# A change to a kernel

A Trainium2 kernel in Tile for eight cores. Each change is traced through the code before it is run; then its result is given, and at the end why.

## The inputs

From the reference program:

~~~python
kernel_name = 'mk_conv_preact_d2_conv_nhwc384_e00607'
def setup_float32(seed: int = 0):
    np.random.seed(seed)
    _w = jnp.asarray
    def _rec_inputs():
        import jax
        import jax.numpy as jnp
        _gk = jax.random.key(0)
        x = -0.000357 + 1 * jax.random.normal(jax.random.fold_in(_gk, 1), (16, 56, 56, 384), jnp.float32)
        return x
    x = _rec_inputs()
    def _L0_conv_setup():
        import math
        import jax, jax.numpy as jnp
        import numpy as np
        WINDOW = 7
        N_HEAD = 12
        DIM_HEAD = 32
        DIM = 384
        SHIFT = True
        BATCH, H, W = (16, 56, 56)
        def _create_mask(ws, d, upper_lower, left_right):
            m = np.zeros((ws * ws, ws * ws), dtype=np.float32)
            if upper_lower:
                m[-d * ws:, :-d * ws] = 1
                m[:-d * ws, -d * ws:] = 1
            if left_right:
                m = m.reshape(ws, ws, ws, ws)
                m[:, -d:, :, :-d] = float('-inf')
                m[:, :-d, :, -d:] = float('-inf')
                m = m.reshape(ws * ws, ws * ws)
            return m
        _D = WINDOW // 2
        UL_MASK = jnp.asarray(_create_mask(WINDOW, _D, True, False) > 0)
        LR_MASK = jnp.asarray(_create_mask(WINDOW, _D, False, True) > 0)
        def _pos_index():
            idx = np.stack(np.meshgrid(np.arange(WINDOW), np.arange(WINDOW), indexing='ij'), -1).reshape(-1, 2)
            dist = idx[None, :, :] - idx[:, None, :] + (WINDOW - 1)
            return jnp.asarray(dist[..., 0] * (2 * WINDOW - 1) + dist[..., 1])
        POS = _pos_index()
        key = jax.random.key(0)
        k1, k2, k3, k4, k5 = jax.random.split(key, 5)
        scale = 1.0 / math.sqrt(DIM)
        return {'x': jax.random.normal(k1, (BATCH, H, W, DIM), dtype=jnp.float32), 'w_qkv': jax.random.normal(k2, (3 * N_HEAD * DIM_HEAD, DIM), dtype=jnp.float32) * scale, 'w_out': jax.random.normal(k3, (DIM, N_HEAD * DIM_HEAD), dtype=jnp.float32) * scale, 'b_out': jax.random.normal(k4, (DIM,), dtype=jnp.float32) * 0.01, 'rel_pos_table': jax.random.normal(k5, ((2 * WINDOW - 1) ** 2, N_HEAD), dtype=jnp.float32) * 0.02}
    _L0_conv_all = _L0_conv_setup()
    _L0_conv_in = {k: v for k, v in _L0_conv_all.items() if k in ('w_qkv', 'w_out', 'b_out', 'rel_pos_table', )}
    del _L0_conv_all
    def _L1_conv_setup():
        import jax, jax.numpy as jnp
        import numpy as np
        from jax import lax
        key = jax.random.key(0)
        k1, k2 = jax.random.split(key)
        x = jax.random.normal(k1, (16, 112, 112, 384), dtype=jnp.float32)
        w = jax.random.normal(k2, (3, 3, 384, 1), dtype=jnp.float32)
        return {'x': x, 'w': w}
    _L1_conv_all = _L1_conv_setup()
    _L1_conv_in = {k: v for k, v in _L1_conv_all.items() if k in ('w', )}
    del _L1_conv_all
    return {
        "x": x,
        "L0_conv_w_qkv": _L0_conv_in["w_qkv"],
        "L0_conv_w_out": _L0_conv_in["w_out"],
        "L0_conv_b_out": _L0_conv_in["b_out"],
        "L0_conv_rel_pos_table": _L0_conv_in["rel_pos_table"],
        "L1_conv_w": _L1_conv_in["w"],
    }
def setup_inputs():
    return {k: jnp.asarray(v).astype(jnp.bfloat16) for k, v in setup_float32(0).items()}
~~~

## The kernel

This version passes the check below. Lines that stand in the diff are not repeated here, as marked.

~~~python
import concourse.bass as bass
import concourse.tile as tile
from concourse import mybir
from concourse.libnrt import (
    PhysicalAddress,
    get_dma_mask_from_physical,
    logical_to_physical_core_id,
)
BF = mybir.dt.bfloat16
F32 = mybir.dt.float32
ALU = mybir.AluOpType
ACTF = mybir.ActivationFunctionType
AX = mybir.AxisListType
ENG = mybir.EngineType
C = 384
HW = 56
NT = HW * HW
NW = 8
WS = 7
ROWN = WS * HW
PADW = HW + 2
NTILE = 26
NPOS = NTILE * 128
PIECES = [(0, 7), (7, 14), (14, 20), (20, 26)]
def rows_done(tiles):
    return min(HW, (tiles * 128 + 2) // PADW)
def input_shard_spec():
    return {"x": (("core_a", "core_b", "hbm"), None, None, None)}
def kernel(tc, ins, outs):
    nc = tc.nc
    _Kernel(tc, nc, ins, outs).run()
def _ap(base, offset, free):
    return bass.AP(base.tensor, base.offset + offset, [list(base.ap[0])] + [list(f) for f in free])
class _Kernel:
    def __init__(self, tc, nc, ins, outs):
        self.tc, self.nc, self.ins, self.out = tc, nc, ins, outs[0]
        self.n_img = ins["x"].shape[0]
    def run(self):
        tc, nc = self.tc, self.nc
        from contextlib import ExitStack
        with ExitStack() as st:
            pool = lambda name, bufs, **k: st.enter_context(tc.tile_pool(name=name, bufs=bufs, **k))
            self.const = pool("const", 1)
            self.big = pool("big", 1)
            self.xtp = pool("xtp", 3)
            self.small = pool("small", 2)
            self.psum = pool("psum", 2, space=bass.MemoryType.PSUM)
            self.land = [
# ... lines 49 to 60 stand in the diff
                shared_outs=lands,
# ... lines 62 to 111 stand in the diff
        nc.gpsimd.memset(self.gt[:], 1.0)
        for sgn, base in ((1, 0), (-1, 11)):
            nc.gpsimd.affine_select(
                out=self.g[:], in_=self.g[:], compare_op=ALU.is_ge, fill=0.0, base=base,
                pattern=[[128 * sgn, 3], [-12 * sgn, 32]], channel_multiplier=sgn,
            )
            nc.gpsimd.affine_select(
# ... lines 119 to 223 stand in the diff
                        xt[:, t, c * 128 : c * 128 + 128],
                        self.ident[0:112, 0:112],
                    )
# ... lines 227 to 233 stand in the diff
        nc, small = self.nc, self.small
        mv = small.tile([128, 3, 2], F32, name="mv")
        for c in range(3):
            nc.vector.bn_aggr(mv[:, c, :], stats[:, c].rearrange("p a b -> p (a b)"))
# ... lines 238 to 244 stand in the diff
        nc.vector.tensor_copy(gs[:, 0:2], gp[:])
# ... lines 246 to 371 stand in the diff
                for ca, cb, dc in ((0, 53, 3), (53, 56, 0)):
                    yv = self.rows(xy, o, dr, dr + b - a, dc, dc + cb - ca)
# ... lines 374 to 407 stand in the diff
        sem = cc.sems[i * len(PIECES) + k]
        ra, rb = rows_done(t0), rows_done(t1)
        mine = lambda s: land[s, t0:t1, :, :].rearrange("t p c -> p t c")
        for arm in tc.SwitchCoreId([ENG.Pool, ENG.SP], n=128):
            rank = arm.logical % 8
            first = arm.logical - rank
            phys0 = logical_to_physical_core_id(first, arm.node_id_4)
            if rank:
                pa = PhysicalAddress.from_phys(phys0, node_id=arm.node_id_4)
                cc.remote_dma(
                    mine(rank),
                    osb[:, 0 : t1 - t0, :],
                    remote_sem=sem,
                    pid=pa.pnc,
                    routing_id=pa.rid,
                    dma_engine_mask=get_dma_mask_from_physical(arm.pa.phys, phys0),
                )
            else:
                total = sum(
                    get_dma_mask_from_physical(
                        logical_to_physical_core_id(first + s, arm.node_id_4), phys0
                    ).bit_count()
                    for s in range(1, 8)
                )
                if i == 0 and k == 0:
                    cc.wait_entry_barrier(synchronizes=[t[:] for t in self.land])
                nc.sync.dma_start(out=mine(0), in_=osb[:, 0 : t1 - t0, :])
                cc.wait_inc(sem, total, acquire=[land[s, t0:t1] for s in range(1, 8)])
                for s in range(8):
                    src = land[s, :, :, :].rearrange("t p c -> (t p) c")[ra * PADW : rb * PADW, :]
                    nc.sync.dma_start(
                        out=self.out[self.n_img * s + i, ra:rb, :, :],
                        in_=src.rearrange("(r w) c -> r w c", w=PADW)[:, 0:HW, :],
                    )
~~~

## The check

Each version is built for the chip and then run in the instruction-level simulator with its race detector on. The run must end, and the outputs must be finite and agree with the reference within bounds. A version can fail by a data race, a semaphore race, a deadlock, NaN or inf, wrong values, a read of memory that it has not written, or a refusal by the build. The simulator fills memory that was never written with NaN and refuses most reads of bytes that still belong to an earlier tile. Tile gives a tile its slot at its first write; tiles of one tag take their slots in the order in which the code first writes them, while other ready work may be reordered; a deadlock over slots is found when the kernel is built.

## Change 1, to the kernel above

~~~diff
--- before.py
+++ after.py
@@ -49,12 +49,19 @@
                 nc.dram_tensor(f"land_{i}", [8, NTILE, 128, C], BF) for i in range(self.n_img)
             ]
             lands = [t[:] for t in self.land]
-            self.buffers()
-            self.consts()
-            xr = [None] * self.n_img
-            xr[0] = self.load_x(0)
+            self.ident = self.const.tile([128, 128], BF, name="ident")
+            self.make_ident(self.ident[:], 128)
+            xt = self.fetch_x(0)
             with tc.tile_pool(name="stage", bufs=1) as self.stage:
+                self.fetch_weights()
+                self.groups()
+                self.image_buffers(0)
+                sc0 = self.load_x(0, xt)
+                self.row_buffers()
                 self.weights()
+                self.expbias()
+                self.conv_weights()
+            self.image_buffers(1)
             self.work = pool("work", 3, reuse_waits="tile")
             with tc.collective(
                 replica_groups=[list(range(8))],
@@ -62,50 +69,96 @@
                 sems=len(lands) * len(PIECES),
             ) as cc:
                 self.cc = cc
-                for i in range(self.n_img):
-                    xn = self.norm1(xr[i])
-                    if i + 1 < self.n_img:
-                        xr[i + 1] = self.load_x(i + 1)
-                    for wr in range(NW):
-                        self.attention_row(xr[i][0], xn, wr)
-                    self.conv(i, xr[i][0])
-    def buffers(self):
-        nc = self.nc
-        big = self.big
-        self.kbd = []
-        self.vbd = []
+                sc1 = None
+                self.norm1(0, sc0, 0)
+                for wr in range(NW):
+                    if wr + 1 < NW:
+                        self.norm1(0, sc0, wr + 1)
+                    if wr == 1:
+                        xt = self.fetch_x(1)
+                    if wr == 3:
+                        sc1 = self.load_x(1, xt)
+                    self.attention_row(0, wr)
+                    if wr >= 5:
+                        self.norm1(1, sc1, wr - 5)
+                sc = self.stats2(0)
+                for wr in range(NW):
+                    if wr + 3 < NW:
+                        self.norm1(1, sc1, wr + 3)
+                    self.attention_row(1, wr)
+                    if wr == 0:
+                        self.norm2(0, sc)
+                    else:
+                        self.conv_tiles(0, 4 * wr - 4, min(4 * wr, NTILE))
+                sc = self.stats2(1)
+                self.norm2(1, sc)
+                self.conv_tiles(1, 0, NTILE)
+    def image_buffers(self, i):
+        nc, big = self.nc, self.big
+        if i == 0:
+            self.xy, self.xn, self.yn = [], [], []
+        t = big.tile([128, 3, NPOS], BF, name=f"xy{i}")
+        for c in range(3):
+            nc.gpsimd.memset(t[:, c, 0 : HW * PADW].rearrange("p (r w) -> p r w", w=PADW)[:, :, HW:PADW], 0.0)
+            nc.gpsimd.memset(t[:, c, HW * PADW :], 0.0)
+        self.xy.append(t)
+        rows = []
+        for wr in range(NW if i == 0 else 0):
+            xn = big.tile([128, 3, 8, 8, 8], BF, name=f"xn{wr}")
+            nc.vector.memset(xn[:, :, :, 7, :], 0.0)
+            nc.vector.memset(xn[:, :, :, 0:7, 7], 0.0)
+            rows.append(xn)
+        self.xn.append(rows if i == 0 else self.xn[0])
+        t = big.tile([128, 3, NPOS + 2 * PADW + 2], BF, name=f"yn{i}")
+        for c in range(3):
+            nc.gpsimd.memset(t[:, c, 0:PADW], 0.0)
+            nc.gpsimd.memset(t[:, c, (HW + 1) * PADW :], 0.0)
+            mid = t[:, c, PADW : (HW + 1) * PADW].rearrange("p (r w) -> p r w", w=PADW)
+            nc.gpsimd.memset(mid[:, :, 0:1], 0.0)
+            nc.gpsimd.memset(mid[:, :, PADW - 1 : PADW], 0.0)
+        self.yn.append(t)
+        if i == 0:
+            self.rec = []
+        self.rec.append(big.tile([128, NW, 4, 12], F32, name=f"rec{i}"))
+    def row_buffers(self):
+        nc, big = self.nc, self.big
+        self.kst, self.qbd, self.vbd, self.p = [], [], [], []
         for s in range(2):
-            kb = big.tile([128, 3, 8, 2, 128], BF, name=f"kbd{s}")
-            nc.gpsimd.memset(kb[:], 0.0)
-            self.kbd.append(kb)
-            vb = big.tile([128, 8, 6, 128], BF, name=f"vbd{s}")
-            nc.gpsimd.memset(vb[:], 0.0)
-            self.vbd.append(vb)
-        self.kst = []
-        for s in range(3):
-            ks = big.tile([128, 8, 64], BF, name=f"kst{s}")
-            nc.gpsimd.memset(ks[:], 0.0)
-            self.kst.append(ks)
-        self.kst_i = 0
-        self.xn = big.tile([128, 3, 64, 8, 8], BF, name="xn")
-        nc.gpsimd.memset(self.xn[:], 0.0)
-        self.yn = big.tile([128, 3, NPOS + 2 * PADW + 2], BF, name="yn")
-        nc.gpsimd.memset(self.yn[:], 0.0)
-        self.xy = []
-        for i in range(self.n_img):
-            t = big.tile([128, 3, NPOS], BF, name=f"xy{i}")
-            nc.gpsimd.memset(t[:], 0.0)
-            self.xy.append(t)
+            kt, qt = [], []
+            for o in range(3):
+                t = big.tile([128, 8, 8, 8], BF, name=f"kst{s}_{o}")
+                nc.vector.memset(t[:, :, 7, :], 0.0)
+                nc.vector.memset(t[:, :, 0:7, 7], 0.0)
+                kt.append(t)
+                t = big.tile([128, 8, 4, 49], BF, name=f"qbd{s}_{o}")
+                (nc.vector if s == 0 else nc.gpsimd).memset(t[:], 0.0)
+                qt.append(t)
+            self.kst.append(kt)
+            self.qbd.append(qt)
+            vt = []
+            for wp in range(4):
+                t = big.tile([128, 2, 12, 33], BF, name=f"vbd{s}_{wp}")
+                for h in range(2):
+                    nc.gpsimd.memset(t[64 * h : 64 * h + 64, 1 - h], 0.0)
+                    nc.gpsimd.memset(t[64 * h : 64 * h + 64, h, :, 32:33], 1.0)
+                vt.append(t)
+            self.vbd.append(vt)
+            pt = []
+            for k in range(6):
+                t = big.tile([128, 408], BF, name=f"p{s}_{k}")
+                nc.gpsimd.memset(t[:, 392:], 1.0)
+                pt.append(t)
+            self.p.append(pt)
     def make_ident(self, t, n):
         nc = self.nc
         nc.gpsimd.memset(t, 1.0)
         nc.gpsimd.affine_select(
             out=t, in_=t, compare_op=ALU.is_equal, fill=0.0, base=0, pattern=[[-1, n]], channel_multiplier=1
         )
-    def consts(self):
+    def groups(self):
         nc, const = self.nc, self.const
-        self.ident = const.tile([128, 128], BF, name="ident")
-        self.make_ident(self.ident[:], 128)
+        self.mhalf = const.tile([32, 1], F32, name="mhalf")
+        nc.gpsimd.memset(self.mhalf[:], -0.5)
         self.g = const.tile([128, 3, 32], F32, name="g")
         nc.gpsimd.memset(self.g[:], 1.0 / 12.0)
         self.gt = const.tile([32, 3, 128], F32, name="gt")
@@ -119,105 +172,111 @@
                 out=self.gt[:], in_=self.gt[:], compare_op=ALU.is_ge, fill=0.0, base=base,
                 pattern=[[128 * sgn, 3], [sgn, 128]], channel_multiplier=-12 * sgn,
             )
+    def fetch_weights(self):
+        nc, stage = self.nc, self.stage
+        ins = self.ins
+        self.wq = []
+        src = ins["L0_conv_w_qkv"][:, :].rearrange("(k o p) c -> p k o c", p=128, o=3)
+        for k in (1, 0, 2):
+            t = stage.tile([128, 3, C], BF, name=f"wq{k}")
+            nc.scalar.dma_start(out=t[:], in_=src[:, k])
+            self.wq.append((k, t))
+        self.traw = stage.tile([49, 8, 8, 12], BF, name="traw")
+        nc.vector.memset(self.traw[:], 0.0)
+        tab = ins["L0_conv_rel_pos_table"][:, :]
+        for a in range(7):
+            src = bass.AP(tab.tensor, tab.offset + a * 13 * 12, [[12, 7], [156, 7], [1, 84]])
+            nc.scalar.dma_start(
+                out=self.traw[7 * a : 7 * a + 7, 0:7, 0:7, :].rearrange("p a b h -> p a (b h)"), in_=src
+            )
+        self.wo = stage.tile([128, 3, C], BF, name="wo")
+        nc.scalar.dma_start(out=self.wo[:], in_=ins["L0_conv_w_out"][:, :].rearrange("(o p) c -> p o c", p=128))
+        self.bo = stage.tile([128, 3], BF, name="bo")
+        nc.scalar.dma_start(out=self.bo[:], in_=ins["L0_conv_b_out"][:].rearrange("(c p) -> p c", p=128))
+        self.cw = stage.tile([128, 3, 9], BF, name="cw")
+        wsrc = ins["L1_conv_w"][:, :, :, :].rearrange("a b (c p) o -> p c (a b o)", p=128)
+        for c in range(3):
+            nc.scalar.dma_start(out=self.cw[:, c, :], in_=wsrc[:, c, :])
     def weights(self):
+        nc, const = self.nc, self.const
+        self.wqt = [const.tile([128, 3, C], BF, name=f"wqt{k}") for k in range(3)]
+        self.wot = const.tile([128, 3, C], BF, name="wot")
+        for src, dst in [(t, self.wqt[k]) for k, t in self.wq] + [(self.wo, self.wot)]:
+            for c in range(3):
+                ps = self.psum.tile([128, 384], BF, name="tp", tag="tp", bufs=2)
+                for q in range(3):
+                    nc.tensor.transpose(ps[:, q * 128 : q * 128 + 128], src[:, q, c * 128 : c * 128 + 128], self.ident[:])
+                nc.vector.tensor_copy(dst[:, c, :], ps[:])
+        self.bout = const.tile([128, 3], F32, name="bout")
+        nc.vector.tensor_copy(self.bout[:], self.bo[:])
+    def conv_weights(self):
         nc, const, stage = self.nc, self.const, self.stage
-        idt = self.ident
-        rev = const.tile([49, 49], BF, name="rev")
+        sg = stage.tile([128, 3, 9], F32, name="sg")
+        sn = stage.tile([128, 3, 9], F32, name="sn")
+        nc.vector.tensor_scalar(sg[:], self.cw[:], 0.0, None, op0=ALU.is_gt)
+        nc.vector.tensor_scalar(sn[:], self.cw[:], 0.0, None, op0=ALU.is_lt)
+        nc.vector.tensor_tensor(sg[:], sg[:], sn[:], op=ALU.subtract)
+        self.dg = const.tile([128, 3, 9, 128], BF, name="dg")
+        for c in range(3):
+            for t in range(9):
+                nc.gpsimd.tensor_scalar(self.dg[:, c, t, :], self.ident[:], sg[:, c, t : t + 1], None, op0=ALU.mult)
+    def expbias(self):
+        nc, const, stage = self.nc, self.const, self.stage
+        rev = stage.tile([49, 49], BF, name="rev")
         nc.gpsimd.memset(rev[:], 1.0)
         nc.gpsimd.affine_select(
             out=rev[:], in_=rev[:], compare_op=ALU.is_equal, fill=0.0, base=-48, pattern=[[1, 49]], channel_multiplier=1
         )
-        wq = stage.tile([128, 9, C], BF, name="wq")
-        nc.scalar.dma_start(out=wq[:], in_=self.ins["L0_conv_w_qkv"][:, :].rearrange("(o p) c -> p o c", p=128))
-        wo = stage.tile([128, 3, C], BF, name="wo")
-        nc.scalar.dma_start(out=wo[:], in_=self.ins["L0_conv_w_out"][:, :].rearrange("(o p) c -> p o c", p=128))
-        self.wqt = const.tile([128, 3, 1152], BF, name="wqt")
-        self.wot = const.tile([128, 3, C], BF, name="wot")
-        for src, dst, n in ((wq, self.wqt, 9), (wo, self.wot, 3)):
-            for c in range(3):
-                for o in range(0, n, 3):
-                    ps = self.psum.tile([128, 384], BF, name="tp", tag="tp", bufs=1)
-                    for q in range(3):
-                        nc.tensor.transpose(ps[:, q * 128 : q * 128 + 128], src[:, o + q, c * 128 : c * 128 + 128], idt[:])
-                    nc.vector.tensor_copy(dst[:, c, o * 128 : o * 128 + 384], ps[:])
-        self.bout = const.tile([128, 3], F32, name="bout")
-        bo = stage.tile([128, 3], BF, name="bo")
-        nc.scalar.dma_start(out=bo[:], in_=self.ins["L0_conv_b_out"][:].rearrange("(c p) -> p c", p=128))
-        nc.vector.tensor_copy(self.bout[:], bo[:])
-        self.expbias(rev)
-        self.ones = const.tile([128, 2, 128], BF, name="onesbd")
-        nc.gpsimd.memset(self.ones[:], 0.0)
-        for e in range(2):
-            for hh in range(2):
-                nc.gpsimd.memset(self.ones[64 * hh : 64 * hh + 64, e, 64 * e + 32 * hh : 64 * e + 32 * hh + 32], 1.0)
-        cw = stage.tile([128, 3, 9], BF, name="cw")
-        wsrc = self.ins["L1_conv_w"][:, :, :, :].rearrange("a b (c p) o -> p c (a b o)", p=128)
-        for c in range(3):
-            nc.scalar.dma_start(out=cw[:, c, :], in_=wsrc[:, c, :])
-        sg = stage.tile([128, 3, 9], F32, name="sg")
-        sn = stage.tile([128, 3, 9], F32, name="sn")
-        nc.vector.tensor_scalar(sg[:], cw[:], 0.0, None, op0=ALU.is_gt)
-        nc.vector.tensor_scalar(sn[:], cw[:], 0.0, None, op0=ALU.is_lt)
-        nc.vector.tensor_tensor(sg[:], sg[:], sn[:], op=ALU.subtract)
-        self.dg = const.tile([128, 3, 9, 128], BF, name="dg")
-        for c in range(3):
-            for t in range(9):
-                nc.gpsimd.tensor_scalar(self.dg[:, c, t, :], idt[:], sg[:, c, t : t + 1], None, op0=ALU.mult)
-    def expbias(self, rev):
-        nc, const, stage = self.nc, self.const, self.stage
-        traw = stage.tile([49, 8, 8, 12], BF, name="traw")
-        nc.vector.memset(traw[:], 0.0)
-        tab = self.ins["L0_conv_rel_pos_table"][:, :]
-        for a in range(7):
-            src = bass.AP(tab.tensor, tab.offset + a * 13 * 12, [[12, 7], [156, 7], [1, 84]])
-            nc.scalar.dma_start(
-                out=traw[7 * a : 7 * a + 7, 0:7, 0:7, :].rearrange("p a b h -> p a (b h)"), in_=src
-            )
         lh = stage.tile([64, 2, 2, 8, 8], BF, name="lh")
         rh = stage.tile([64, 2, 7, 7], BF, name="rh")
-        nc.vector.memset(lh[:], 0.0)
-        nc.vector.memset(rh[:], 0.0)
+        nc.gpsimd.memset(lh[:], 0.0)
+        nc.gpsimd.memset(rh[:], 0.0)
         for h in range(2):
-            nc.vector.memset(lh[0:1, 0, h, 0:7, 0:7], 1.0)
-            nc.vector.memset(lh[0:1, 1, h, 4:7, 0:7], 1.0)
-            nc.vector.memset(lh[32:33, 1, h, 0:4, 0:7], 1.0)
-        nc.vector.memset(rh[0:1, 0, :, :], 1.0)
-        nc.vector.memset(rh[0:1, 1, 4:7, :], 1.0)
-        nc.vector.memset(rh[32:33, 1, 0:4, :], 1.0)
+            nc.gpsimd.memset(lh[0:1, 0, h, 0:7, 0:7], 1.0)
+            nc.gpsimd.memset(lh[0:1, 1, h, 4:7, 0:7], 1.0)
+            nc.gpsimd.memset(lh[32:33, 1, h, 0:4, 0:7], 1.0)
+        nc.gpsimd.memset(rh[0:1, 0, :, :], 1.0)
+        nc.gpsimd.memset(rh[0:1, 1, 4:7, :], 1.0)
+        nc.gpsimd.memset(rh[32:33, 1, 0:4, :], 1.0)
         mps = self.psum.tile([128, 2, 49], F32, name="mps", tag="s")
         for m in range(2):
             nc.tensor.matmul(
                 mps[:, m, :], lh[:, m].rearrange("p h a b -> p (h a b)"), rh[:, m].rearrange("p a b -> p (a b)"),
                 start=True, stop=True,
             )
-        masks = stage.tile([128, 2, 49], BF, name="masks")
+        masks = stage.tile([128, 2, 49], F32, name="masks")
         nc.vector.tensor_copy(masks[:], mps[:])
-        eps = self.psum.tile([128, 6, 49], F32, name="eps_ps", tag="s")
-        tf = traw[:].rearrange("p a b h -> p (a b) h")
-        for h in range(12):
-            o = 64 * (h % 2)
-            nc.tensor.matmul(eps[o : o + 64, h // 2, :], tf[:, :, h], rev[:], start=True, stop=True)
-        eb = stage.tile([128, 6, 49], F32, name="ebase")
-        nc.scalar.activation(eb[:], eps[:], ACTF.Exp)
-        self.eb = const.tile([128, 2, 6, 8, 49], BF, name="eb")
-        for p in range(6):
-            src = eb[:, p : p + 1, :].to_broadcast([128, 8, 49])
-            for m in range(2):
-                nc.gpsimd.tensor_tensor(
-                    self.eb[:, m, p], src, masks[:, m : m + 1, :].to_broadcast([128, 8, 49]), op=ALU.mult
-                )
-    def load_x(self, i):
+        tf = self.traw[:].rearrange("p a b h -> p (a b) h")
+        eb = stage.tile([128, 12, 49], F32, name="ebase")
+        for q in range(2):
+            eps = self.psum.tile([128, 6, 49], F32, name="eps_ps", tag="s")
+            for h in range(6):
+                for o in (0, 64):
+                    nc.tensor.matmul(eps[o : o + 64, h, :], tf[:, :, 6 * q + h], rev[:], start=True, stop=True)
+            nc.scalar.activation(eb[:, 6 * q : 6 * q + 6, :], eps[:], ACTF.Exp)
+        self.eb = const.tile([128, 2, 12, 49], BF, name="eb")
+        for m in range(2):
+            nc.vector.tensor_tensor(
+                self.eb[:, m], eb[:], masks[:, m : m + 1, :].to_broadcast([128, 12, 49]), op=ALU.mult
+            )
+    def fetch_x(self, i):
         nc = self.nc
-        xs = self.ins["x"]
+        xts = []
+        for gq in range(7):
+            xt = self.xtp.tile([112, 4, C], BF, name="xt", bufs=4)
+            nc.sync.dma_start(
+                out=xt[:], in_=self.ins["x"][i, 8 * gq : 8 * gq + 8, :, :].rearrange("(t r) w c -> (r w) t c", r=2)
+            )
+            xts.append(xt)
+        return xts
+    def load_x(self, i, xts):
+        nc = self.nc
         xy = self.xy[i]
         stats = self.small.tile([128, 3, 7, 6], F32, name="stats")
         for gq in range(7):
-            xt = self.xtp.tile([112, 4, C], BF, name="xt", bufs=3)
-            nc.sync.dma_start(
-                out=xt[:], in_=xs[i, 8 * gq : 8 * gq + 8, :, :].rearrange("(t r) w c -> (r w) t c", r=2)
-            )
-            for c in range(3):
-                ps = self.psum.tile([128, 8, HW], BF, name="tp", tag="tp", bufs=1)
+            xt = xts[gq]
+            for c in range(3):
+                ps = self.psum.tile([128, 8, HW], BF, name="tp", tag="tp", bufs=2)
                 for t in range(4):
                     nc.tensor.transpose(
                         ps[:, 2 * t : 2 * t + 2, :].rearrange("p r w -> p (r w)"),
@@ -227,7 +286,7 @@
                 dst = self.rows(xy, c, 8 * gq, 8 * gq + 8)
                 nc.scalar.copy(dst, ps[:])
                 nc.vector.bn_stats(stats[:, c, gq, :], dst)
-        return xy, self.scale_shift(stats)
+        return self.scale_shift(stats)
     def rows(self, t, c, a, b, ca=0, cb=HW):
         return t[:, c, 0 : HW * PADW].rearrange("p (r w) -> p r w", w=PADW)[:, a:b, ca:cb]
     def scale_shift(self, stats):
@@ -238,7 +297,7 @@
         sq = small.tile([128, 3, 1], F32, name="sq")
         nc.vector.tensor_tensor(sq[:], mv[:, :, 0:1], mv[:, :, 0:1], op=ALU.mult)
         nc.vector.tensor_tensor(mv[:, :, 1:2], mv[:, :, 1:2], sq[:], op=ALU.add)
-        gp = self.psum.tile([32, 2], F32, name="gp", tag="tp", bufs=1)
+        gp = self.psum.tile([32, 2], F32, name="gp", tag="tp", bufs=2)
         for c in range(3):
             nc.tensor.matmul(gp[:], self.g[:, c, :], mv[:, c, :], start=(c == 0), stop=(c == 2))
         gs = small.tile([32, 4], F32, name="gs")
@@ -246,126 +305,116 @@
         nc.vector.tensor_tensor(gs[:, 2:3], gs[:, 0:1], gs[:, 0:1], op=ALU.mult)
         nc.vector.tensor_tensor(gs[:, 1:2], gs[:, 1:2], gs[:, 2:3], op=ALU.subtract)
         nc.vector.tensor_scalar(gs[:, 1:2], gs[:, 1:2], 0.0, 1e-5, op0=ALU.max, op1=ALU.add)
-        nc.scalar.activation(gs[:, 3:4], gs[:, 1:2], ACTF.Ln)
         ab = small.tile([32, 2], F32, name="ab")
-        nc.scalar.activation(ab[:, 0:1], gs[:, 3:4], ACTF.Exp, scale=-0.5)
+        nc.gpsimd.tensor_tensor(ab[:, 0:1], gs[:, 1:2], self.mhalf[:], op=ALU.pow)
         nc.vector.scalar_tensor_tensor(
             ab[:, 1:2], gs[:, 0:1], -1.0, ab[:, 0:1], op0=ALU.mult, op1=ALU.mult
         )
-        bp = self.psum.tile([128, 3, 2], F32, name="bp", tag="tp", bufs=1)
+        bp = self.psum.tile([128, 3, 2], F32, name="bp", tag="tp", bufs=2)
         for c in range(3):
             nc.tensor.matmul(bp[:, c, :], self.gt[:, c, :], ab[:], start=True, stop=True)
-        sc = small.tile([128, 3, 2], F32, name="sc")
+        sc = small.tile([128, 3, 2], F32, name="sc", bufs=4)
         nc.vector.tensor_copy(sc[:], bp[:])
         return sc
-    def norm1(self, xrs):
+    def norm1(self, i, sc, wr):
         nc = self.nc
-        xy, sc = xrs
-        for wr in range(NW):
-            for c in range(3):
-                def put(dst, src):
-                    nc.vector.tensor_scalar(dst, src, sc[:, c, 0:1], sc[:, c, 1:2], op0=ALU.mult, op1=ALU.add)
-                for a, b, r in self.segments(wr):
-                    xw = self.xn[:, c, 8 * wr : 8 * wr + 8, a:b, :]
-                    put(
-                        xw[:, 0:7, :, 0:7],
-                        self.rows(xy, c, r, r + b - a, 3, 52).rearrange("p r (w q) -> p w r q", q=7),
-                    )
-                    put(xw[:, 7, :, 0:4], self.rows(xy, c, r, r + b - a, 52, 56))
-                    put(xw[:, 7, :, 4:7], self.rows(xy, c, r, r + b - a, 0, 3))
-        return self.xn
+        xy = self.xy[i]
+        for c in range(3):
+            def put(dst, src):
+                nc.vector.tensor_scalar(dst, src, sc[:, c, 0:1], sc[:, c, 1:2], op0=ALU.mult, op1=ALU.add)
+            for a, b, r in self.segments(wr):
+                xw = self.xn[i][wr][:, c, :, a:b, :]
+                put(
+                    xw[:, 0:7, :, 0:7],
+                    self.rows(xy, c, r, r + b - a, 3, 52).rearrange("p r (w q) -> p w r q", q=7),
+                )
+                put(xw[:, 7, :, 0:4], self.rows(xy, c, r, r + b - a, 52, 56))
+                put(xw[:, 7, :, 4:7], self.rows(xy, c, r, r + b - a, 0, 3))
     @staticmethod
     def segments(wr):
         return [(0, 7, WS * wr + 3)] if wr < 7 else [(0, 4, 52), (4, 7, 0)]
-    def attention_row(self, xy, xn, wr):
+    def attention_row(self, i, wr):
         nc, work, psum = self.nc, self.work, self.psum
-        kbd, vbd = self.kbd[wr % 2], self.vbd[wr % 2]
-        rows = [xn[:, c, 8 * wr : 8 * wr + 8, 0:7, 0:7] for c in range(3)]
-        qs = []
+        xy, xn = self.xy[i], self.xn[i][wr]
+        kst, qbd, vbd, p = self.kst[wr % 2], self.qbd[wr % 2], self.vbd[wr % 2], self.p[wr % 2]
+        rows = [xn[:, c, :, 0:7, 0:7] for c in range(3)]
+        def project(k, o):
+            ps = psum.tile([128, 8, 7, 7], F32, name="mm", tag="mm", bufs=2)
+            for c in range(3):
+                nc.tensor.matmul(
+                    ps[:], self.wqt[k][:, c, 128 * o : 128 * o + 128], rows[c], start=(c == 0), stop=(c == 2)
+                )
+            return ps
+        for o in range(3):
+            ps = project(1, o)
+            nc.scalar.copy(kst[o][:, :, 0:7, 0:7], ps[:])
+            ps = project(0, o)
+            for j in range(4):
+                r = slice(32 * j, 32 * j + 32)
+                nc.scalar.copy(qbd[o][r, :, j, :], ps[r].rearrange("p w a b -> p w (a b)"))
+            for b in range(2):
+                s = psum.tile([128, 2, 196], F32, name="s", tag="s", bufs=2)
+                for k in range(2):
+                    for h in range(2):
+                        w = 4 * b + 2 * k + h
+                        nc.tensor.matmul(
+                            s[64 * h : 64 * h + 64, k, :],
+                            kst[o][:, w].rearrange("p a b -> p (a b)"),
+                            qbd[o][:, w].rearrange("p j q -> p (j q)"),
+                            start=True, stop=True,
+                        )
+                pt = p[2 * o + b][:, 0:392].rearrange("p (k x) -> p k x", k=2)
+                nc.scalar.activation(pt, s[:], ACTF.Exp, scale=32.0 ** -0.5)
+                e = self.eb[:, 1 if wr == 7 else 0, 4 * o : 4 * o + 4, :].rearrange("p j q -> p (j q)")
+                nc.vector.tensor_tensor(pt, pt, _ap(e, 0, [[0, 2], [1, 196]]), op=ALU.mult)
+        for wp in range(4):
+            ps = psum.tile([128, 12, 32], F32, name="mm", tag="mm", bufs=2)
+            for c in range(3):
+                st = xn[:, c, 2 * wp : 2 * wp + 2].rearrange("p w a b -> p (w a b)")
+                nc.tensor.matmul(
+                    ps[:].rearrange("p h d -> p (h d)"), st, self.wqt[2][:, c, :], start=(c == 0), stop=(c == 2)
+                )
+            nc.vector.tensor_copy(vbd[wp][0:64, 0, :, 0:32], ps[0:64])
+            nc.scalar.copy(vbd[wp][64:128, 1, :, 0:32], ps[64:128])
+        ons = []
+        for wp in range(4):
+            b, k = wp // 2, wp % 2
+            pv = psum.tile([128, 12, 33], F32, name="pv", tag="pv", bufs=2)
+            for hd in range(12):
+                o, j = hd // 4, hd % 4
+                f = 196 * k + 49 * j
+                for h in range(2):
+                    nc.tensor.matmul(
+                        pv[64 * h : 64 * h + 64, hd, :], p[2 * o + b][:, f : f + 64], vbd[wp][:, h, hd, :],
+                        start=True, stop=True,
+                    )
+            rec = self.rec[i][:, wr, wp, :]
+            nc.vector.reciprocal(rec, pv[:, :, 32])
+            on = work.tile([128, 12, 32], BF, name="on", bufs=8)
+            nc.vector.tensor_tensor(
+                on[:], pv[:, :, 0:32], rec.rearrange("p (h u) -> p h u", u=1).to_broadcast([128, 12, 32]), op=ALU.mult
+            )
+            ons.append(on)
+        ots = []
         for o in range(3):
             ps = psum.tile([128, 8, 7, 7], F32, name="mm", tag="mm", bufs=2)
-            for c in range(3):
+            for wp in range(4):
                 nc.tensor.matmul(
-                    ps[:], self.wqt[:, c, C + 128 * o : C + 128 * o + 128], rows[c], start=(c == 0), stop=(c == 2)
-                )
-            ks = self.kst[self.kst_i % 3]
-            self.kst_i += 1
-            nc.scalar.copy(ks[:].rearrange("p w (r q) -> p w r q", q=8)[:, :, 0:7, 0:7], ps[:])
-            for j in range(4):
-                nc.sync.dma_start(
-                    out=kbd[32 * j : 32 * j + 32, o, :, j // 2, 64 * (j % 2) : 64 * (j % 2) + 64],
-                    in_=ks[32 * j : 32 * j + 32, :, :],
-                )
-        for o in range(3):
-            ps = psum.tile([128, 8, 7, 7], F32, name="mm", tag="mm", bufs=2)
-            for c in range(3):
-                nc.tensor.matmul(
-                    ps[:], self.wqt[:, c, 128 * o : 128 * o + 128], rows[c], start=(c == 0), stop=(c == 2)
-                )
-            q = work.tile([128, 8, 49], BF, name="q", bufs=4)
-            nc.scalar.copy(q[:], ps[:].rearrange("p w a b -> p w (a b)"))
-            qs.append(q)
-        wv = [self.wqt[:, c, 2 * C :].rearrange("p (m t d) -> p t m d", t=2, d=32) for c in range(3)]
-        for w2 in range(4):
-            ps = psum.tile([128, 2, 192], F32, name="v", tag="v", bufs=1)
-            for k in range(2):
-                w = 2 * w2 + k
-                for h in range(2):
-                    for c in range(3):
-                        st = xn[:, c, 8 * wr + w].rearrange("p a b -> p (a b)")
-                        nc.tensor.matmul(
-                            ps[64 * h : 64 * h + 64, k, :], st, wv[c][:, h], start=(c == 0), stop=(c == 2)
-                        )
-            for h in range(2):
-                dst = _ap(
-                    vbd[64 * h : 64 * h + 64, 2 * w2, 0, 0:1], 32 * h, [[256, 6], [192, 2], [1, 32]]
-                )
-                src = ps[64 * h : 64 * h + 64].rearrange("p k (g e d) -> p (k g) e d", e=2, d=32)
-                if h == 0:
-                    nc.vector.tensor_copy(dst, src)
-                else:
-                    nc.scalar.copy(dst, src)
-        os_ = []
-        for o in range(3):
-            sums = psum.tile([128, 392], F32, name="sums", tag="sums", bufs=1)
-            pv = psum.tile([128, 8, 49], F32, name="pv", tag="pv", bufs=1)
-            ps_ = []
-            for e in range(2):
-                s = psum.tile([128, 8, 49], F32, name="s", tag="s", bufs=2)
-                for w in range(8):
-                    nc.tensor.matmul(s[:, w, :], kbd[:, o, w, e, :], qs[o][:, w, :], start=True, stop=True)
-                p = work.tile([128, 8, 49], BF, name="p", bufs=4)
-                nc.scalar.activation(p[:], s[:], ACTF.Exp, scale=32.0 ** -0.5)
-                nc.vector.tensor_tensor(p[:], p[:], self.eb[:, 1 if wr == 7 else 0, 2 * o + e], op=ALU.mult)
-                ps_.append(p)
-            for e in range(2):
-                nc.tensor.matmul(
-                    sums[:], self.ones[:, e, :], ps_[e][:].rearrange("p w q -> p (w q)"), start=(e == 0), stop=(e == 1)
-                )
-            for w in range(8):
-                for e in range(2):
-                    nc.tensor.matmul(
-                        pv[:, w, :], vbd[:, w, 2 * o + e, :], ps_[e][:, w, :], start=(e == 0), stop=(e == 1)
-                    )
-            ls = work.tile([128, 392], F32, name="ls", bufs=2)
-            nc.scalar.activation(ls[:], sums[:], ACTF.Ln)
-            rec = work.tile([128, 392], F32, name="rec", bufs=2)
-            nc.scalar.activation(rec[:], ls[:], ACTF.Exp, scale=-1.0)
+                    ps[:, 2 * wp : 2 * wp + 2].rearrange("p w a b -> p w (a b)"),
+                    ons[wp][:].rearrange("p h d -> p (h d)")[:, 128 * o : 128 * o + 128],
+                    _ap(self.ident[:], 0, [[64, 2], [1, 49]]),
+                    start=True, stop=True,
+                )
             ot = work.tile([128, 7, 8, 7], BF, name="ot", bufs=6)
-            nc.vector.tensor_tensor(
-                ot[:].rearrange("p r w q -> p w r q"),
-                pv[:].rearrange("p w (r q) -> p w r q", q=7),
-                rec[:].rearrange("p (w r q) -> p w r q", r=7, q=7),
-                op=ALU.mult,
-            )
-            os_.append(ot)
+            nc.scalar.copy(ot[:].rearrange("p r w q -> p w r q"), ps[:])
+            ots.append(ot)
         for o in range(3):
             ps = psum.tile([128, 7, HW], F32, name="mm", tag="mm", bufs=2)
             for c in range(3):
                 nc.tensor.matmul(
                     ps[:].rearrange("p r w -> p (r w)"),
                     self.wot[:, c, 128 * o : 128 * o + 128],
-                    os_[c][:].rearrange("p r w q -> p (r w q)"),
+                    ots[c][:].rearrange("p r w q -> p (r w q)"),
                     start=(c == 0), stop=(c == 2),
                 )
             for a, b, dr in self.segments(wr):
@@ -374,34 +423,42 @@
                     nc.vector.scalar_tensor_tensor(
                         yv, ps[:, a:b, ca:cb], self.bout[:, o : o + 1], yv, op0=ALU.add, op1=ALU.add
                     )
-    def conv(self, i, y):
-        nc = self.nc
+    def stats2(self, i):
+        nc, y = self.nc, self.xy[i]
         stats = self.small.tile([128, 3, 7, 6], F32, name="stats")
-        for c in range(3):
-            for k in range(7):
+        for k in (1, 2, 3, 4, 5, 0, 6):
+            for c in range(3):
                 nc.vector.bn_stats(stats[:, c, k, :], self.rows(y, c, 8 * k, 8 * k + 8))
-        sc = self.scale_shift(stats)
-        for c in range(3):
-            nc.vector.tensor_scalar(
-                self.yn[:, c, 0 : PADW * PADW].rearrange("p (r w) -> p r w", w=PADW)[:, 1:57, 1:57],
-                self.rows(y, c, 0, HW),
-                sc[:, c, 0:1], sc[:, c, 1:2], op0=ALU.mult, op1=ALU.add,
-            )
-        for k, (t0, t1) in enumerate(PIECES):
-            osb = self.work.tile([128, 7, C], BF, name="osb", bufs=2)
-            for t in range(t0, t1):
-                p0 = 128 * t
-                ps = self.psum.tile([128, C], F32, name="cv", tag="tp", bufs=1)
-                for c in range(3):
-                    cs = slice(128 * c, 128 * c + 128)
-                    for tap in range(9):
-                        o = p0 + (tap // 3) * PADW + tap % 3
-                        nc.tensor.matmul(
-                            ps[:, cs], self.yn[:, c, o : o + 128], self.dg[:, c, tap, :], start=(tap == 0), stop=False
-                        )
-                    nc.tensor.matmul(ps[:, cs], y[:, c, p0 : p0 + 128], self.ident[:], start=False, stop=True)
-                nc.scalar.copy(osb[:, t - t0, :], ps[:])
-            self.ship(i, k, t0, t1, osb)
+        return self.scale_shift(stats)
+    def norm2(self, i, sc):
+        nc, y = self.nc, self.xy[i]
+        for a, b in ((0, 16), (16, 36), (36, HW)):
+            for c in range(3):
+                nc.vector.tensor_scalar(
+                    self.yn[i][:, c, 0 : PADW * PADW].rearrange("p (r w) -> p r w", w=PADW)[:, 1 + a : 1 + b, 1:57],
+                    self.rows(y, c, a, b),
+                    sc[:, c, 0:1], sc[:, c, 1:2], op0=ALU.mult, op1=ALU.add,
+                )
+    def conv_tiles(self, i, ta, tb):
+        nc, y, yn = self.nc, self.xy[i], self.yn[i]
+        for t in range(ta, tb):
+            k = [q for q, (t0, t1) in enumerate(PIECES) if t0 <= t < t1][0]
+            t0, t1 = PIECES[k]
+            if t == t0:
+                self.osb = self.work.tile([128, 7, C], BF, name="osb", bufs=2)
+            p0 = 128 * t
+            ps = self.psum.tile([128, C], F32, name="cv", tag="tp", bufs=2)
+            for c in range(3):
+                cs = slice(128 * c, 128 * c + 128)
+                for tap in range(9):
+                    o = p0 + (tap // 3) * PADW + tap % 3
+                    nc.tensor.matmul(
+                        ps[:, cs], yn[:, c, o : o + 128], self.dg[:, c, tap, :], start=(tap == 0), stop=False
+                    )
+                nc.tensor.matmul(ps[:, cs], y[:, c, p0 : p0 + 128], self.ident[:], start=False, stop=True)
+            nc.scalar.copy(self.osb[:, t - t0, :], ps[:])
+            if t == t1 - 1:
+                self.ship(i, k, t0, t1, self.osb)
     def ship(self, i, k, t0, t1, osb):
         tc, nc, cc = self.tc, self.nc, self.cc
         land = self.land[i]
~~~

### Trace

1. Hunks, in order.
   - `run`: `ident` and `fetch_x(0)` come first, then `stage` wraps all weight work. `image_buffers(1)` follows the stage, and image 0's conv is interleaved with image 1's attention.
   - `image_buffers`/`row_buffers`: `xy{i}`, eight `xn{wr}` shared by both images, `yn{i}`, `rec{i}`, `kst`, `qbd`, `vbd`, `p`; only pads are memset, except in `qbd` and `vbd`.
   - `groups`, `fetch_weights`, `weights`, `conv_weights`, `expbias`: the constants are split; `eb` becomes [128,2,12,49].
   - `fetch_x`/`load_x`: DMA apart from use, tag `xt` with 4 slots.
   - `scale_shift`: Ln/Exp replaced by a GpSimd `pow`; `sc` gets 4 slots.
   - `norm1`, `attention_row`: per row; keys on partitions, the softmax sum taken from a ones column.
   - `stats2`, `norm2`, `conv_tiles`: conv split by tiles; `osb` kept on `self`.

2. PSUM banks. The tags left are `tp`, `s`, `mm`, `pv`, each with 2 slots: 8 banks. The largest rows are `pv` 12·33·4 = 1584 B, `s` 392·4 = 1568 B and `cv` 1536 B. Each fits in one 2 KiB bank, the matmul limit the Trainium skill gives under PSUM.

3. SBUF bytes per partition, each tile rounded up to 32.
   - const: ident 256, mhalf 32, g 384, gt 1536, wqt 6912, wot 2304, bout 32, dg 6912, eb 2368 = 20736.
   - big: xy 39936, xn 24576, yn 41408, rec 3072, kst 6144, qbd 18816, vbd 12800, p 9984 = 156736.
   - xt 12288. small: 1024 + 4·64 + 128 = 1408. work: on 6144, ot 4800, osb 10752 = 21696.
   - The sum is 212864. The Trainium skill's SBUF page puts the usable space near 208 KiB = 212992, so 128 B remain. The stage needs about 15 KB, but it is closed before `work` opens. The total fits, with almost nothing to spare; any further reserved bytes cannot be seen here.

4. Can the seven `xt` DMAs deadlock on four slots? `fetch_x(0)` writes tiles 0 to 3; tile 4 needs tile 0 released. Tile 0's readers are the transposes in `load_x`, later in the code. They need `ident` and `tp`, not tile 4, and other ready work may pass the waiting write. `tp` first writes for group 0 precede those of group 4. For image 1, `fetch_x(1)` is at `wr == 1` and `load_x(1, xt)` at `wr == 3`; nothing in rows 1 and 2 needs `xt` or `tp`. No cycle forms.

5. Scores. `kst[o][:, w]` is [128, 64], four heads by 32 on the contraction; `qbd[o][:, w]` is [128, 196] with head j only in rows 32j. The product at partitions 64h holds key by (j, query). The window is `4 * b + 2 * k + h`: b=0,k=0 gives 0,1; b=1,k=1 gives 6,7. `kst` padding is memset at row 7 and column 7, and the copy fills the 7×7, so every byte is written. `qbd` is zeroed whole first.

6. Bias and mask. `eps[o : o + 64, h, :]` for o = 0 and 64 and q = 0, 1 gives all 12 heads on both halves. `mps` has partitions (h a b); padded keys have zero in `lh`, so `eb` is 0 there. Thus p is zero at padded keys and the ones in `vbd` column 32 cannot inflate the sum. `_ap(e, 0, [[0, 2], [1, 196]])` repeats four heads for both k, matching `pt`'s [2,196].

7. Values. `st` flattens two padded windows to 128 columns, so output partitions are 64h + key. `vbd[wp][0:64, 0]` and `[64:128, 1]` get values; the `1 - h` halves are zeroed and column 32 is set to 1.0. All bytes are written.

8. Does `p[..][:, f : f + 64]` run past written data? `f = 196 * k + 49 * j`: first trip 0..63, j=3,k=0 147..210, last 343..406. Columns 392..407 are memset to 1.0, so 406 is inside. Output rows 49..63 are junk but finite: their sums are of other positive columns, or 64 from the ones. With `wr == 7` each query still has keys in its group, so no reciprocal of zero.

9. Selecting back. `_ap(self.ident[:], 0, [[64, 2], [1, 49]])` takes columns 0..48 and 64..112, so junk rows meet only zeros. `ons[wp]` columns 128o.. are heads 4o to 4o+3, the order `wot` chunk c contracts. Output [128,2,49] fits `ps[:, 2wp:2wp+2]`. Every matmul here is its own group, so `start=True` clearing bank bits destroys no open sum.

10. Two engines on one bank: `nc.vector.tensor_copy(vbd[wp][0:64...` and `nc.scalar.copy(vbd[wp][64:128...` read one `mm` bank. Their halves are different quadrants, which the Trainium skill's PSUM page reports as clean, and Tile orders the pair besides.

11. Shared `xn`: is a row overwritten early? `norm1(1, sc1, wr - 5)` at wr = 5, 6, 7 writes rows 0, 1, 2 after `attention_row(0, wr)`, whose earlier trips read them; tracked accesses order that. The second loop writes 3..7 at wr 0..4, each before its own attention row. `sc1` is set at wr 3, before its use at 5. Padding survives, since `norm1` writes only 7×7.

12. In-place residual: `attention_row(i, wr)` writes only `segments(wr)`. The segments are disjoint (row 7: rows 52..55 and 0..2), and `norm1` of that row came earlier in the code.

13. Conv. `norm2` covers rows 0..15, 16..35, 36..55; the `yn` borders are columns 0 and 57, row 0, and 3306 to 3445. Tile 25 reads up to 3200 + 118 + 127 = 3445: in bounds. `xy` tail 3248..3327 and columns 56, 57 are zeroed. Trips: wr=1 gives tiles 0..3, wr=2 4..7 (ships at 6, new `osb` at 7), wr=7 24..25. All 26 are covered, and four ships per image keep the order of `sems` index `i * 4 + k`.

14. `sc` is taken four times in four slots; `stats` four times in two, each dead after `bn_aggr`. `pow` on GpSimd has SBUF operands `gs` and `mhalf`, so PSUM is not touched; the base is at least 1e-5. Whether the builder takes `pow` there, the Trainium skill does not say.

15. In `ship`, rank 0's waits hold Pool and SP, while peers wait for nothing of rank 0 beyond the entry barrier. `fetch_x(1)` stands before the first ship in the code, so no wait is added in a ring.

16. Weighing: no fault follows from the printed lines. The riskiest new access is the 64-wide read of `p` past its head, closed by `nc.gpsimd.memset(t[:, 392:], 1.0)`. The residual risks are 128 B of free SBUF and the builder's view of `pow`, both a build refusal. The forecast is that the version passes.

Verdict before the run: it passes the check (chance of passing: 70 in 100).

### Result

The version was refused by the build.

~~~text
ValueError: Not enough space for pool "work" with 21.1875 kb per partition, max_allocated=0 in MemoryType.SB. There was 21.15625 kb per partition left
Pool allocated at kernel.py:61
~~~

## Trying a fix

The build wants 21.1875 kb for pool "work" and has 21.15625 kb: 21696 B against 21664 B, short by 32 B. The need is step 3's own figure: eight `on` slots of 768 B, six `ot` of 800 B, two `osb` of 5376 B. The space left is where the step erred. Its other pools recount to 191168 B, which from 212992 B leaves 21824 B; the build has 160 B less, likely reserved. The change filled the memory with the second `yn`, the eight `xn`, `qbd` and `p`. A repair must free at least 32 B in any open pool. `on` is the mildest place: `attention_row` takes four of these tiles and reads all four in the same row, so seven slots still hold one row and most of the next.

~~~diff
--- before.py
+++ after.py
@@ -391,5 +391,5 @@
             rec = self.rec[i][:, wr, wp, :]
             nc.vector.reciprocal(rec, pv[:, :, 32])
-            on = work.tile([128, 12, 32], BF, name="on", bufs=8)
+            on = work.tile([128, 12, 32], BF, name="on", bufs=7)
             nc.vector.tensor_tensor(
                 on[:], pv[:, :, 0:32], rec.rearrange("p (h u) -> p h u", u=1).to_broadcast([128, 12, 32]), op=ALU.mult
~~~

Seven slots bring "work" to 20928 B against 21664 B, leaving 736 B. No cycle over slots arises: the fourth `on` of a row waits only for the previous row's first, whose readers are earlier in the code. No access pattern or value changes. The remaining risk is a second fault hidden by the refusal, such as the GpSimd `pow` or the seven `xt` writes on four slots. Chance of passing: 77 in 100.

The patched version passed the check.

The run confirms that the shortage is gone, that nothing else was hidden, and that seven `on` slots cause no deadlock; no chip ran it. The patch cures the fault and gives up one slot of possible overlap. A sixth `ot` slot was another place: a row takes three. The "eight `xn`" did not fill the memory: 3072 · 8 = 24576 bytes equals the old single `xn`. Nor did `qbd` add to it: its 18816 bytes take the place of the 24576 bytes of `kbd`. The 160 B being reserved remains a guess.

## Why change 1 failed

A pool must fit in the bytes that the pools already open leave, and the exact remainder comes from the message, since the Trainium skill's SBUF page gives the usable space as approximate. Before the change the same pools recount to 204608 bytes with two images per core, which left thousands of bytes. The change raised that by 8256, although `work` itself shrank from 28224.

On a chip. The build refuses this version, so no program exists and nothing reaches a chip.

The trace in hindsight. Step 3 went wrong. Its sums were right, and both the request for `work` and the total follow from the shapes. It then took "near 208 KiB" as exactly 212992 and closed with "The total fits". A margin of 128 bytes is four 32-byte units, too thin against an approximate limit. The step itself noted that further reserved bytes could not be seen. Step 16 listed the space as a risk, yet the verdict gave 70 for a pass.

Step 15 is also false if by the waits of rank 0 that "hold Pool and SP" it means `cc.wait_inc` itself. By default `cc.wait_inc` executes nothing and holds no engine; later accesses on that core to the buffers in `acquire=` wait for the count. Here these are the SP DMAs that read `land`; no Pool wait comes from it.

Step 14's doubt about `pow` is settled by the patched version, which keeps that line and passed.

Step 2's list of the largest PSUM rows leaves out `mm`: its [128, 8, 7, 7] float32 tile takes 1568 bytes, more than `cv`. It too fits in one bank, so the count of 8 banks stands.

To carry over. When a change resizes many SBUF pools and the padded total comes within a few hundred bytes of an approximate limit, do not count it as fitting. Weigh a refusal as likely, since a limit 160 bytes below 208 KiB decided this case.
